# A change to a kernel

A Trainium2 kernel in raw Bass. Each change is traced through the code before it is run; then its result is given, and at the end why.

## The inputs

The reference program's inputs, by name, type and shape:

~~~text
L0_attn_x: float32 [4, 1024, 128]
L0_attn_W1: float32 [128, 256]
L0_attn_b1: float32 [256]
L0_attn_W2: float32 [128, 256]
L0_attn_b2: float32 [256]
L0_attn_conv_w: float32 [256, 4]
L0_attn_conv_b: float32 [256]
L0_attn_A_log: float32 [256, 16]
L0_attn_x_proj_w: float32 [256, 96]
L0_attn_dt_proj_w: float32 [64, 256]
L0_attn_dt_proj_b: float32 [256]
L0_attn_D_skip: float32 [256]
L0_attn_Wo: float32 [256, 128]
L0_attn_bo: float32 [128]
L0_ffn_router_w: float32 [8, 128]
L0_ffn_gate_w: float32 [8, 352, 128]
L0_ffn_up_w: float32 [8, 352, 128]
L0_ffn_down_w: float32 [8, 128, 352]
L0_c: float32 [4, 128]
L0_wmod: float32 [128, 768]
~~~

## The kernel

This version passes the check below. Parts that the changes do not touch are left out, as marked.

~~~python
from contextlib import ExitStack
import concourse.bass as bass
from concourse import mybir
fp32 = mybir.dt.float32
fp32r = mybir.dt.float32r
int32 = mybir.dt.int32
ALU = mybir.AluOpType
ACT = mybir.ActivationFunctionType
AX = mybir.AxisListType
ds = bass.ds
P = 128
BATCH, SEQ, HID = 4, 1024, 128
MLP, NSTATE, DTRANK, CONVK = 256, 16, 64, 4
EXPERTS, INTER, TOPK = 8, 352, 2
NTOK = BATCH * SEQ
HALVES = MLP // P
BANK = 512
CH = SEQ // P
SEG = SEQ // BANK
LN_EPS = 1e-5
PROJ = DTRANK + 2 * NSTATE
GAPS = 2 * NSTATE
RING, DA_SLOTS, C_SLOTS = 4, 4, 2
INNER = [(c * P, min(P, INTER - c * P)) for c in range(-(-INTER // P))]
# ... lines 25 to 27 left out
def tiles_for(rows):
    return -(-(rows * TOPK * SEQ // P + EXPERTS - 1) // XS_SLOTS) * XS_SLOTS
SHARED_TILES, LAST_TILES = tiles_for(SHARED), tiles_for(1)
TILES = SHARED_TILES + LAST_TILES
REGION = SHARED * SEQ + P
SPARE_TILES = SHARED_TILES - SHARED * TOPK * SEQ // P
MIX_STEP = SHARED_TILES + 6
TAIL_GAP = 4
DVE_PRODUCTS = (10, 12, 13, 14, 15)
def wait(eng, signal, count):
    if not (isinstance(count, int) and count <= 0):
# ... lines 39 to 45 stand in the diff
        def sb(name, shape, dt=fp32):
            return ctx.enter_context(nc.sbuf_tensor(name, shape, dt))
        def sem(name):
            return ctx.enter_context(nc.semaphore(name))
        xT = sb("xT", [P, NTOK])
# ... lines 51 to 54 left out
        pick = sb("pick", [2 * 2 * NSTATE, 2 * NSTATE], fp32r)
        w1 = sb("w1", [P, MLP])
        w2 = sb("w2", [P, MLP])
        wo = sb("wo", [P, HALVES, HID])
        xproj = sb("xproj", [P, HALVES, PROJ])
# ... lines 60 to 65 stand in the diff
        bo = sb("bo", [P, 1])
        Ddiag = sb("Ddiag", [P, HALVES, P])
        router = sb("router", [P, EXPERTS])
        cT = sb("cT", [P, BATCH])
        siluc = sb("siluc", [P, BATCH])
        mod = sb("mod", [P, 6, BATCH])
# ... lines 72 to 74 left out
        before = sb("before", [P, EXPERTS, EXPERTS])
        tile_i = sb("tile_i", [P, SHARED_TILES], int32)
        tile_f = sb("tile_f", [P, SHARED_TILES])
        lane_i = sb("lane_i", [P, 1], int32)
        lane_f = sb("lane_f", [P, 1])
        region_f = sb("region_f", [P, EXPERTS])
# ... lines 81 to 90 stand in the diff
        u = stream[:, 0:ROWW].rearrange("p (a s) -> p a s", a=HALVES)
        dd = stream[:, ROWW:].rearrange("p (r k a s) -> p r k a s", r=2, k=2, a=HALVES)
        gate = sb("gate", [P, 2, HALVES, SEQ])
        xdt = sb("xdt", [DTRANK, SEQ])
        bcs = sb("bcs", [2 * 2 * NSTATE, 2, SEQ], fp32r)
        ysb = sb("ysb", [P, CH, MLP])
        Csb = sb("Csb", [P, C_SLOTS, SEQ])
        dA = sb("dA", [P, DA_SLOTS, SEQ])
        ring = sb("ring", [P, RING, HALVES, SEQ])
# ... lines 100 to 123 left out
        shift = sb("shift", [P, SHARED * TOPK * CH * EXPERTS])
        moved = sb("moved", [P, SHARED * TOPK * CH])
        pad = sb("pad", [P, EXPERTS], int32)
        tile_row = sb("tile_row", [P, SHARED_TILES], int32)
        wsel = sb("wsel", [P, BATCH, TOPK * CH])
# ... lines 129 to 140 stand in the diff
        gate_w = stream[:, 0:EXPERTS * INTER]
        up_w = stream[:, EXPERTS * INTER:2 * EXPERTS * INTER]
        down_w = dA[:, :, :].rearrange("p r s -> p (r s)")[:, 0:NIN * EXPERTS * HID].rearrange("p (c m) -> p c m", c=NIN)
        gath = gate[:, :, :, :].rearrange("p r a s -> p (r a s)").rearrange("p (q j h) -> p q j h", j=TOPK, h=HID)
        GATH_SLOTS = 2 * ROWW // (TOPK * HID)
        def tiles_of(area, at, count, width=P):
            return area[:, at:at + count * width].rearrange("p (k h) -> p k h", k=count)
# ... lines 148 to 154 stand in the diff
            return psum[:, i * BANK:(i + n) * BANK]
        PY = bank(0, 4)
        PYc = PY.rearrange("p (c m) -> p c m", c=CH)
        PBC = [bank(4), bank(5)]
        PF = bank(6, 2)
# ... lines 160 to 166 stand in the diff
        READS = {"xproj": 3, "prefix": 2}
        loaded = {n: sem(f"load_{n}") for n in ("c", "attn", "gateup", "down")}
        loaded_x = [sem(f"loaded_x{b}") for b in range(BATCH)]
        zeroed = sem("zeroed")
        setup = sem("setup")
        siluc_ready, mod_filled, mod_step, a_exp = (sem(n) for n in ("siluc_ready", "mod_filled", "mod_step", "a_exp"))
        sq_ready = [sem(f"sq{k}_ready") for k in range(2)]
        lnv_ready = [sem(f"lnv{k}_ready") for k in range(2)]
        y0_ready = [sem(f"y0{k}_ready") for k in range(2)]
# ... lines 176 to 183 stand in the diff
        b_filled, dbu_ready, c_filled, c_copied, da_ready, scanned, prod_ready, dve_prod_ready, summed = (
            sem(n) for n in ("b_filled", "dbu_ready", "c_filled", "c_copied", "da_ready", "scanned", "prod_ready", "dve_prod_ready",
                             "summed"))
        y_out, x1_ready = sem("y_out"), sem("x1_ready")
        route, prob_exp, chosen_ready, pos_ready, pos_kept, table_written, table_cleared, rowstep, wsum, wsel_ready, place, table, group, padded = (
            sem(n) for n in ("route", "prob_exp", "chosen_ready", "pos_ready", "pos_kept", "table_written", "table_cleared", "rowstep",
                             "wsum", "wsel_ready", "place", "table", "group", "padded"))
        xs_loaded = [sem(f"xs_loaded{k}") for k in range(XS_SLOTS)]
        xt_filled, xt_read, g_filled, u_filled, tanh_ready, sg_ready, inner_ready, it_filled, it_read, o_filled, o_read = (
            sem(n) for n in ("xt_filled", "xt_read", "g_filled", "u_filled", "tanh_ready", "sg_ready", "inner_ready",
                             "it_filled", "it_read", "o_filled", "o_read"))
        ys_stored = [sem(f"ys_stored{k}") for k in range(XS_SLOTS)]
# ... lines 196 to 205 stand in the diff
        def scattered_before(eng, b):
            if isinstance(b, int):
                wait(eng, table_written, writes(b))
            else:
                eng.wait_ge(prod_ready, (b + 1) * NSTATE + 1)
# ... lines 211 to 222 left out
        def each_gap(b, work):
            for gap in range(GAPS):
                work(gap, b)
        def rows(first, inside, last, eng):
# ... lines 227 to 229 left out
            last(BATCH - 1)
# ... lines 231 to 246 left out
        def _(sp):
            sp.dma_start(cT[:, :], cT_d).then_inc(loaded["c"], 16)
            sp.dma_start(wmod, wmod_d.rearrange("h (k m) -> h k m", k=6)).then_inc(loaded["c"], 16)
            sp.dma_start(bo[:, :], bo_d).then_inc(loaded["c"], 16)
            sp.dma_start(xT[:, 0:SEQ], xT_d[:, 0:SEQ]).then_inc(loaded_x[0], 16)
            sp.dma_start(w1[:, :], w1_d).then_inc(loaded["attn"], 16)
            sp.dma_start(w2[:, :], w2_d).then_inc(loaded["attn"], 16)
            sp.dma_start(wo[:, :, :], wo_d.rearrange("(a p) m -> p a m", p=P)).then_inc(loaded["attn"], 16)
            sp.dma_start(xproj[:, :, :], xproj_d.rearrange("(a p) m -> p a m", p=P)).then_inc(loaded["attn"], 16)
# ... lines 256 to 261 stand in the diff
                sp.dma_start(xT[:, b * SEQ:(b + 1) * SEQ], xT_d[:, b * SEQ:(b + 1) * SEQ]).then_inc(loaded_x[b], 16)
            sp.wait_ge(zeroed, 1)
            for table_, first, n in ((xs_d[1], 0, LAST_TILES), (xs_d[0], EXPERTS * REGION, SPARE_TILES)):
                sp.dma_start(table_[first:first + n * P, :].rearrange("(k p) h -> p k h", p=P),
                             zeros[:, :].unsqueeze(1).to_broadcast([P, n, HID])).then_inc(table_cleared, 16)
            sp.wait_ge(summed, (BATCH - 1) * NSTATE + 1)
            sp.dma_start(gate_w, gate_d).then_inc(loaded["gateup"], 16)
            sp.dma_start(up_w, up_d).then_inc(loaded["gateup"], 16)
            sp.wait_ge(scanned, BATCH * NSTATE * HALVES)
            sp.wait_ge(table_written, writes(SHARED))
            sp.wait_ge(padded, 16 * EXPERTS)
            sp.wait_ge(group, GROUP_STEPS)
            rounds, shared_rounds = TILES // XS_SLOTS, SHARED_TILES // XS_SLOTS
            def load(i, k, shared):
                t = i * XS_SLOTS + k
                row = (sp.value_load(tile_row[0:1, ds(t, 1)], min_val=0, max_val=EXPERTS * REGION + (SPARE_TILES - 1) * P)
                       if shared else (t - SHARED_TILES) * P)
                if not isinstance(i, int) or i > 0:
                    sp.wait_ge(xt_filled, t + (1 - XS_SLOTS))
                sp.dma_start(xs[:, k, :], xs_d[1 - shared][ds(row, P), :]).then_inc(xs_loaded[k], 16)
            for k in range(XS_SLOTS):
                load(0, k, True)
            for c, (i0, k) in enumerate(INNER):
                sp.dma_start(down_w[0:k, c, :].rearrange("i (e h) -> i e h", e=EXPERTS),
                             down_d.rearrange("(e i) h -> i e h", e=EXPERTS)[i0:i0 + k, :, :]).then_inc(loaded["down"], 16)
            def store(i, k, shared):
                t = i * XS_SLOTS + k
                sp.wait_ge(o_read, t + 1)
                sp.dma_start(ys_d[1 - shared][ds((t if shared else t - SHARED_TILES) * P, P), :], ob[:, k, :]
# ... lines 291 to 294 left out
            for first, end in zip(cuts, cuts[1:]):
                if first == shared_rounds - 2:
                    sp.wait_ge(table_written, writes(BATCH))
# ... lines 298 to 304 left out
            for k in range(XS_SLOTS):
                sp.wait_ge(ys_stored[k], 16 * (TILES // XS_SLOTS))
# ... lines 307 to 371 left out
        def _(pe):
            def product(out, lhsT, rhs, start=True, stop=True):
                return nc.tensor.matmul(out, lhsT, rhs, start=start, stop=stop)
            def turn(out, block_in, start=True):
                return nc.tensor.matmul(out, block_in, ident[0:block_in.shape[0], 0:block_in.shape[0]],
                                        is_transpose=True, start=start, stop=True, skip_group_check=True)
            before_fill = [None]
            def fill(name, b, work):
                if before_fill[0]:
                    pe.wait_ge(*before_fill[0])
                work().then_inc(filled[name], 1)
                before_fill[0] = (read[name], READS.get(name, 1) * (b + 1))
            def mean(b, k):
                def work():
                    for g in range(SEG):
                        last = product(PF[:, g * BANK:(g + 1) * BANK], mean_w[:, :], xT[:, ds(b * SEQ + g * BANK, BANK)])
                    return last
                fill(f"mean{k}", b, work)
            def var(b, k):
                pe.wait_ge(sq_ready[k], b + 1)
                def work():
                    for c in range(CH):
                        last = product(PF[:, c:c + 1], sq[:, c * P:(c + 1) * P], mean_w[:, 0:1])
                    return last
                fill(f"var{k}", b, work)
            def rstd(b, k):
                pe.wait_ge(rstd_ready[k], b + 1)
                def work():
                    for c in range(CH):
                        last = turn(PF[:, c * P:(c + 1) * P], small[:, 5, c:c + 1].to_broadcast([P, P]))
                    return last
                fill(f"rstd{k}", b, work)
            def from_h(name, b, w, a):
                def work():
                    for g in range(SEG):
                        last = product(PF[:, g * BANK:(g + 1) * BANK], w[:, a * P:(a + 1) * P],
                                       hT[:, g * BANK:(g + 1) * BANK])
                    return last
                fill(f"{name}{a}", b, work)
            def front(gap, b):
# ... lines 412 to 416 left out
                            pe.wait_ge(loaded_x[row], 16)
                    mean(b, 0)
                if gap == 3:
                    var(b, 0)
                if gap == 6:
# ... lines 422 to 433 stand in the diff
                                last = product(PF[0:PROJ, g * BANK:(g + 1) * BANK], xproj[:, a, :],
                                               u[:, a, g * BANK:(g + 1) * BANK], a == 0, a == HALVES - 1)
                        return last
                    fill("xproj", b, work)
                if gap in (21, 23):
                    a = gap // 2 - 10
                    def work():
                        for g in range(SEG):
                            last = product(PF[:, g * BANK:(g + 1) * BANK], dtw[:, a * P:(a + 1) * P],
                                           xdt[:, g * BANK:(g + 1) * BANK])
                        return last
                    fill(f"dt{a}", b, work)
            def tail(gap, b):
                if gap in (4, 5):
                    a = gap - 4
                    pe.wait_ge(y_out, b + 1)
                    def work():
                        for c in range(CH):
                            last = turn(PF[:, c * P:(c + 1) * P], ysb[:, c, a * P:(a + 1) * P])
                        return last
                    fill(f"yT{a}", b, work)
                if gap == 9:
                    pe.wait_ge(read["yT1"], b + 1)
                    def work():
                        for g in range(SEG):
                            for a in range(HALVES):
                                last = product(PF[:, g * BANK:(g + 1) * BANK], wo[:, a, :],
                                               yg[:, a, g * BANK:(g + 1) * BANK], a == 0, a == HALVES - 1)
                        return last
                    fill("wo", b, work)
# ... lines 464 to 467 left out
                    var(b, 1)
                if gap == 15:
                    rstd(b, 1)
                if gap == 17:
# ... lines 472 to 484 stand in the diff
                    pe.wait_ge(chosen_ready, b + 1)
                    def work():
                        product(PF[:, 0:RW], below[:, :], both[:, :])
                        return product(PF[:, BANK:BANK + RW], ones[:, :], both[:, :])
                    fill("prefix", b, work)
            def add_state(b, n):
                wait_product(pe, b, n)
                for c in range(CH):
                    for a in range(HALVES):
                        last = turn(PYc[:, c, a * P:(a + 1) * P], ring[:, n % RING, a, c * P:(c + 1) * P], start=False)
                last.then_inc(summed, 1)
            def start_y(b):
                wait(pe, y_out, b)
# ... lines 498 to 501 left out
            def fill_row(b, row, g, out, signal, done, count):
                last_read = value(pe, count)
                pe.wait_ge(mod_step, MOD_STEPS)
                wait(pe, done, last_read)
                product(out[g], pick[:, row:row + 1].to_broadcast([2 * 2 * NSTATE, P]),
                        bcs[:, ds(b % 2, 1), g * BANK:(g + 1) * BANK].squeeze(1)).then_inc(signal, 1)
            def fill_b(b, n):
                for g in range(SEG):
                    fill_row(b, n, g, PBC, b_filled, c_copied, (b * NSTATE + n - 1) * SEG + g + 1)
            def fill_c(b, n):
# ... lines 512 to 518 stand in the diff
                    if n + 1 < NSTATE:
                        fill_b(b, n + 1)
                    elif front_b is not None:
                        fill_b(front_b, 0)
                    if n == 2:
# ... lines 524 to 535 left out
            pe.wait_ge(loaded["c"], 48)
            pe.wait_ge(siluc_ready, 1)
            for k in range(6):
                last = product(PBC[0][:, k * BATCH:(k + 1) * BATCH], wmod[:, k, :], siluc[:, :])
            last.then_inc(mod_filled, 1)
            pe.wait_ge(setup, SETUP)
            pe.wait_ge(loaded["attn"], 16 * ATTN_LOADS)
            pe.wait_ge(mod_step, MOD_STEPS)
# ... lines 544 to 548 left out
            before_fill[0] = (read["prefix"], READS["prefix"] * (BATCH - 1))
            pe.wait_ge(loaded["gateup"], 32)
# ... lines 551 to 556 left out
            def gate_up(k, par, e):
                pe.wait_ge(xt_read, k + 1)
                wait(pe, sg_ready, k - 1)
                product(PG(par)[:, 0:INTER], xsT[:, par % 2, :], gate_w[:, ds(e * INTER, INTER)]).then_inc(g_filled, 1)
                wait(pe, inner_ready, k)
                product(PU[:, 0:INTER], xsT[:, par % 2, :], up_w[:, ds(e * INTER, INTER)]).then_inc(u_filled, 1)
            def turn_inner(k, par):
                pe.wait_ge(inner_ready, k + 1)
                wait(pe, it_read, k)
                for c, (i0, w) in enumerate(INNER):
                    last = turn(PI[0:w, c * P:(c + 1) * P], inner[:, par % 2, i0:i0 + w])
                last.then_inc(it_filled, 1)
            def down(k, par, e):
# ... lines 570 to 573 left out
                for c, (i0, w) in enumerate(INNER):
                    last = product(PO, innerT[0:w, par % 2, c * P:(c + 1) * P],
                                   down_w[0:w, c, ds(e * HID, HID)], c == 0, c == NIN - 1)
                last.then_inc(o_filled, 1)
            def combine(m):
                h, rest = divmod(m, CH // SEG)
                if rest == 0 and 1 <= h <= BATCH * SEG:
                    h -= 1
                    wait(pe, mt_read, h)
                    pe.wait_ge(mixed, (h + 1) * (CH // SEG * TOPK))
                    for c in range(CH // SEG):
                        last = turn(PM[:, c * P:(c + 1) * P], mix[:, h % SEG * (CH // SEG) + c, :])
                    last.then_inc(mt_filled, 1)
            def tile(k, par, rnd):
# ... lines 588 to 592 left out
                if not static or k + 1 < TILES:
# ... lines 594 to 596 left out
                    wait(pe, xt_read, k + 1)
                    turn(PX, xs[:, slot, :]).then_inc(xt_filled, 1)
# ... lines 599 to 608 left out
            turn(PX, xs[:, 0, :]).then_inc(xt_filled, 1)
            tile_schedule(pe, tile, tail, combine)
        @block.scalar
        def _(act):
            def square(b, k):
                act.wait_ge(read[f"mean{k}"], b + 1)
                nc.scalar.activation(sq, xc, ACT.Square).then_inc(sq_ready[k], 1)
            def rsqrt_seed(b, k):
                act.wait_ge(read[f"var{k}"], b + 1)
                nc.scalar.activation(small[:, 1, :], small[:, 0, :], ACT.Ln).then_inc(lnv_ready[k], 1)
                act.wait_ge(lnv_ready[k], b + 1)
                nc.scalar.activation(small[:, 2, :], small[:, 1, :], ACT.Exp, scale=-0.5).then_inc(y0_ready[k], 1)
            def modulate(b, k):
# ... lines 622 to 628 stand in the diff
                if gap == 2:
                    square(b, 0)
                if gap == 4:
# ... lines 632 to 664 stand in the diff
                if gap in (22, 24):
                    a = gap // 2 - 11
                    act.wait_ge(filled[f"dt{a}"], b + 1)
                    nc.scalar.activation(v_sb[:, a, :], PF, ACT.Identity, bias=cols[:, 3, a:a + 1]
                                         ).then_inc(read[f"dt{a}"], 1)
                if gap in (23, 25):
                    a = gap // 2 - 11
                    act.wait_ge(read[f"dt{a}"], b + 1)
                    nc.scalar.activation(e_sb[:, a, :], v_sb[:, a, :], ACT.Abs).then_inc(av_ready, 1)
                    act.wait_ge(av_ready, b * HALVES + a + 1)
                    nc.scalar.activation(e_sb[:, a, :], e_sb[:, a, :], ACT.Exp, scale=-1.0).then_inc(e_ready, 1)
                if gap in (24, 26):
                    a = gap // 2 - 12
                    act.wait_ge(e_ready, b * HALVES + a + 1)
                    nc.scalar.activation(w_sb[:, a, :], e_sb[:, a, :], ACT.Identity, bias=1.0).then_inc(w_ready, 1)
# ... lines 680 to 683 left out
            def tail(gap, b):
# ... lines 685 to 687 left out
                if gap == 9:
                    count = value(act, b + 1)
                    act.wait_ge(mod_step, MOD_STEPS)
                    act.wait_ge(filled["wo"], count)
                    nc.scalar.activation(o_sb, PF, ACT.Identity, scale=gahalf[:, ds(b, 1)], bias=gabo[:, ds(b, 1)]
                                         ).then_inc(read["wo"], 1)
# ... lines 694 to 702 left out
                if gap == 19:
                    act.wait_ge(filled["rows"], b + 1)
                    act.wait_ge(table_cleared, 16 * 2)
                    scattered_before(act, b)
                    nc.scalar.copy(h2r[:, :, :].rearrange("p c h -> p (c h)"), PF).then_inc(read["rows"], 1)
# ... lines 708 to 712 left out
            def decays(b, n):
                for a in range(HALVES):
# ... lines 715 to 720 left out
                    nc.scalar.activation(dA[:, (n * HALVES + a) % DA_SLOTS, :].unsqueeze(1),
                                         dd[:, ds(b % 2, 1), 0, a, :], ACT.Exp,
                                         scale=A[:, a, n:n + 1]).then_inc(da_ready, 1)
# ... lines 724 to 738 left out
            act.wait_ge(loaded["attn"], 16 * ATTN_LOADS)
            nc.scalar.activation(A[:, :, :], A[:, :, :], ACT.Exp).then_inc(a_exp, 1)
            act.wait_ge(mod_step, MOD_STEPS)
# ... lines 742 to 746 left out
            def tile(k, par, rnd):
                static = isinstance(k, int)
                if not static or k < TILES:
                    act.wait_ge(g_filled, k + 1)
                    wait(act, sg_ready, k - 1)
                    nc.scalar.activation(th[:, par % 2, :], PG(par)[:, 0:INTER], ACT.Tanh, scale=0.5
                                         ).then_inc(tanh_ready, 1)
                if not static or 0 <= k - 1 < TILES:
                    act.wait_ge(it_filled, k)
                    wait(act, o_filled, k - 2)
                    nc.scalar.copy(innerT[:, (par - 1) % 2, :], PI[:, 0:NIN * P]).then_inc(it_read, 1)
            def combine(m):
                h, rest = divmod(m - 3, CH // SEG)
                if rest == 0 and 1 <= h <= BATCH * SEG:
                    act.wait_ge(mt_read, h)
                    cut = slice((h - 1) * BANK, h * BANK)
                    act.dma_start(outT_d[:, cut], xT[:, cut]).then_inc(stored, 16)
            tile_schedule(act, tile, tail, combine)
            act.wait_ge(stored, 16 * BATCH * SEG)
        @block.vector
        def _(dve):
            V = nc.vector
            def center(b, k):
                dve.wait_ge(filled[f"mean{k}"], b + 1)
                V.tensor_tensor(xc, xT[:, ds(b * SEQ, SEQ)], PF, ALU.subtract).then_inc(read[f"mean{k}"], 1)
            def variance(b, k):
                dve.wait_ge(filled[f"var{k}"], b + 1)
                V.tensor_scalar(small[:, 0, :], PF[:, 0:CH], LN_EPS, None, ALU.add).then_inc(read[f"var{k}"], 1)
            def rsqrt(b, k):
                dve.wait_ge(y0_ready[k], b + 1)
                V.tensor_tensor(small[:, 3, :], small[:, 0, :], small[:, 2, :], ALU.mult).then_inc(newton[k], 1)
                dve.wait_ge(newton[k], b * 3 + 1)
                V.tensor_tensor(small[:, 4, :], small[:, 3, :], small[:, 2, :], ALU.mult).then_inc(newton[k], 1)
                dve.wait_ge(newton[k], b * 3 + 2)
                V.tensor_scalar(small[:, 3, :], small[:, 4, :], -0.5, 1.5, ALU.mult, ALU.add).then_inc(newton[k], 1)
                dve.wait_ge(newton[k], b * 3 + 3)
                V.tensor_tensor(small[:, 5, :], small[:, 3, :], small[:, 2, :], ALU.mult).then_inc(rstd_ready[k], 1)
# ... lines 784 to 793 stand in the diff
                    center(b, 0)
                if gap == 4:
                    variance(b, 0)
                if gap == 6:
# ... lines 798 to 813 stand in the diff
                    V.tensor_copy(bcs[0:2 * NSTATE, ds(par, 1), :], rows_in).then_inc(read["xproj"], 1)
                    dve.wait_ge(read["xproj"], b * 3 + 2)
                    V.tensor_tensor(bcs[2 * NSTATE:4 * NSTATE, ds(par, 1), :], rows_in,
                                    bcs[0:2 * NSTATE, ds(par, 1), :].bitcast(fp32), ALU.subtract
                                    ).then_inc(read["xproj"], 1)
                half_of = {27: (lost, 0), 28: (lost, 1), 29: (log_part, 0), 30: (log_part, 1)}
                if gap in half_of:
                    work, a = half_of[gap]
                    work(b, a)
                if gap == 31:
                    dve.wait_ge(delta_ready, (b + 1) * HALVES)
                    for a in range(HALVES):
                        V.tensor_tensor(dd[:, ds(par, 1), 1, a, :], dd[:, ds(par, 1), 0, a, :], u[:, a, :].unsqueeze(1),
                                        ALU.mult).then_inc(du_ready, 1)
            def lost(b, a):
                count = b * HALVES + a + 1
                dve.wait_ge(w_ready, count)
                V.scalar_tensor_tensor(e_sb[:, a, :], w_sb[:, a, :], 1.0, e_sb[:, a, :], ALU.subtract, ALU.subtract
                                       ).then_inc(lost_ready, 1)
                dve.wait_ge(lost_ready, count)
                V.scalar_tensor_tensor(v_sb[:, a, :], v_sb[:, a, :], 0.0, e_sb[:, a, :], ALU.max, ALU.subtract
                                       ).then_inc(softplus_step, 1)
            def log_part(b, a):
                count = b * HALVES + a + 1
                dve.wait_ge(lw_ready, count)
                V.scalar_tensor_tensor(lw_sb[:, a, :], w_sb[:, a, :], 1.0, lw_sb[:, a, :], ALU.is_gt, ALU.mult
# ... lines 840 to 842 left out
                V.tensor_tensor(dd[:, ds(b % 2, 1), 0, a, :], v_sb[:, a, :].unsqueeze(1), lw_sb[:, a, :].unsqueeze(1),
                                ALU.add).then_inc(delta_ready, 1)
            def per_chunk(v):
                return v.unsqueeze(2).to_broadcast([P, CH, EXPERTS])
            def by_expert(v, n=CH):
                return v.rearrange("p (c e) -> p c e", e=EXPERTS)
            def tail(gap, b):
# ... lines 850 to 854 left out
                if gap in (5, 6):
                    a = gap - 5
                    dve.wait_ge(filled[f"yT{a}"], b + 1)
                    V.scalar_tensor_tensor(yg[:, a, :].unsqueeze(1), gate[:, ds(b % 2, 1), a, :], 1.0, PF.unsqueeze(1),
                                           ALU.add, ALU.mult).then_inc(read[f"yT{a}"], 1)
# ... lines 860 to 913 left out
            def positions(b):
                last = isinstance(b, int) and b == BATCH - 1
# ... lines 916 to 993 left out
            def scan(b, tail_b, front_b):
                dve.wait_ge(du_ready, (b + 1) * HALVES)
                for n in range(NSTATE):
                    step = b * NSTATE + n
                    wait(dve, summed, step - RING + 1)
                    for g in range(SEG):
                        cut = slice(g * BANK, (g + 1) * BANK)
                        dve.wait_ge(b_filled, step * SEG + g + 1)
# ... lines 1002 to 1005 left out
                    dve.wait_ge(dbu_ready, (step + 1) * SEG)
                    for a in range(HALVES):
                        dve.wait_ge(da_ready, step * HALVES + a + 1)
                        V.tensor_tensor_scan(ring[:, n % RING, a, :], dA[:, (n * HALVES + a) % DA_SLOTS, :],
                                             ring[:, n % RING, a, :], 0.0, ALU.mult, ALU.add).then_inc(scanned, 1)
                    if on_dve(b, n):
                        dve.wait_ge(scanned, (step + 1) * HALVES)
                        dve.wait_ge(c_copied, (step + 1) * SEG)
                        V.tensor_tensor(ring[:, n % RING], ring[:, n % RING],
                                        Csb[:, n % C_SLOTS, :].unsqueeze(1).to_broadcast([P, HALVES, SEQ]), ALU.mult
                                        ).then_inc(dve_prod_ready, 1)
                    gap_work(2 * n + 1, tail_b, front_b)
            V.memset(mean_w[:, :], 1.0 / HID).then_inc(mod_step, 1)
            V.memset(sums[:, :, :, :], 0.0).then_inc(mod_step, 1)
            V.memset(half[:, :], 0.5).then_inc(mod_step, 1)
            dve.wait_ge(setup, SETUP)
            V.tensor_tensor(pick[:, :], ident[0:4 * NSTATE, 0:2 * NSTATE], ident[0:4 * NSTATE, 2 * NSTATE:4 * NSTATE],
                            ALU.add).then_inc(mod_step, 1)
            V.tensor_copy(tile_f[:, :], tile_i[:, :]).then_inc(mod_step, 1)
            V.tensor_copy(lane_f[:, :], lane_i[:, :]).then_inc(mod_step, 1)
            V.tensor_scalar(region_f[:, :], tile_i[:, 0:EXPERTS], float(REGION), None, ALU.mult).then_inc(mod_step, 1)
            V.tensor_scalar(starts[:, :], tile_i[:, 0:EXPERTS], float(REGION), None, ALU.mult).then_inc(mod_step, 1)
            dve.wait_ge(mod_filled, 1)
            V.tensor_copy(mod[:, :, :], PBC[0][:, 0:6 * BATCH].rearrange("p (k b) -> p k b", k=6)).then_inc(mod_step, 1)
            dve.wait_ge(mod_step, 9)
            gates = mod[:, 2:6:3, :]
            V.tensor_scalar(modt[:, :, :], gates, -1.0, 0.25, ALU.mult, ALU.max).then_inc(mod_step, 1)
            dve.wait_ge(mod_step, 10)
            V.tensor_tensor(modt[:, :, :], modt[:, :, :], gates, ALU.max).then_inc(mod_step, 1)
            V.tensor_scalar(mod[:, 1:5:3, :], mod[:, 1:5:3, :], 1.0, None, ALU.add).then_inc(mod_step, 1)
            dve.wait_ge(mod_step, 12)
            V.tensor_scalar(gates, gates, 0.0, 2.0, ALU.is_ge, ALU.mult).then_inc(mod_step, 1)
            dve.wait_ge(mod_step, 13)
            V.scalar_tensor_tensor(gates, gates, -1.0, modt[:, :, :], ALU.add, ALU.mult).then_inc(mod_step, 1)
            dve.wait_ge(mod_step, 14)
            V.tensor_scalar(gabo[:, :], mod[:, 2, :], bo[:, 0:1], None, ALU.mult).then_inc(mod_step, 1)
            V.tensor_scalar(gahalf[:, :], mod[:, 2, :], 0.5, None, ALU.mult).then_inc(mod_step, 1)
            dve.wait_ge(loaded["attn"], 16 * ATTN_LOADS)
# ... lines 1044 to 1049 stand in the diff
            each_gap(0, front)
            rows(lambda b: scan(b, None, b + 1), lambda b: scan(b, b - 1, b + 1), lambda b: scan(b, b - 1, None), dve)
            def turned(k, par):
                dve.wait_ge(xt_filled, k + 1)
                wait(dve, u_filled, k - 1)
                V.tensor_copy(xsT[:, par % 2, :], PX).then_inc(xt_read, 1)
            def tile(k, par, rnd):
# ... lines 1057 to 1059 left out
                if not static or 0 <= k - 3 < TILES:
                    slot = (par - 3) % XS_SLOTS
                    dve.wait_ge(o_filled, k - 2)
                    wait(dve, ys_stored[slot], 16 * (rnd + (-1 if par < 3 else 0)))
                    V.tensor_copy(ob[:, slot, :], PO).then_inc(o_read, 1)
                if not static or k < TILES:
                    dve.wait_ge(tanh_ready, k + 1)
                    wait(dve, inner_ready, k - 1)
                    V.scalar_tensor_tensor(sg[:, par % 2, :], th[:, par % 2, :], 1.0, PG(par)[:, 0:INTER], ALU.add, ALU.mult
# ... lines 1069 to 1071 left out
                    wait(dve, it_filled, k - 1)
                    V.tensor_tensor(inner[:, par % 2, :], sg[:, par % 2, :], PU[:, 0:INTER], ALU.mult).then_inc(inner_ready, 1)
            def combine(m):
                b, c = divmod(m, CH)
                if b < BATCH:
                    wait(dve, mt_filled, (m - CH) // (CH // SEG) + 1)
                    dve.wait_ge(gathered[m % GATH_SLOTS], 16 * TOPK * (m // GATH_SLOTS + 1))
                    V.tensor_scalar(mix[:, c, :], gath[:, m % GATH_SLOTS, 0, :], wsel[:, b, c:c + 1], None, ALU.mult
                                    ).then_inc(mixed, 1)
                    dve.wait_ge(mixed, 2 * m + 1)
                    V.scalar_tensor_tensor(mix[:, c, :], gath[:, m % GATH_SLOTS, 1, :], wsel[:, b, CH + c:CH + c + 1],
                                           mix[:, c, :], ALU.mult, ALU.add).then_inc(mixed, 1)
                h, rest = divmod(m - 1, CH // SEG)
                if rest == 0 and 1 <= h <= BATCH * SEG:
                    h -= 1
                    cut = slice(h * BANK, (h + 1) * BANK)
                    dve.wait_ge(mt_filled, h + 1)
                    V.scalar_tensor_tensor(xT[:, cut], PM, mod[:, 5, h // SEG:h // SEG + 1], xT[:, cut], ALU.mult, ALU.add
# ... lines 1090 to 1092 left out
def kernel(**inputs):
# ... lines 1094 to 1096 left out
    from concourse.bass_utils import run_bass_kernel_spmd
    a = {k: np.asarray(v) for k, v in inputs.items()}
    at, ff = "L0_attn_", "L0_ffn_"
    columns = np.stack([a[at + k].reshape(HALVES, P) for k in ("b1", "b2", "conv_b", "dt_proj_b", "D_skip")])
    arrays = {
# ... lines 1102 to 1107 stand in the diff
        "up": a[ff + "up_w"].reshape(EXPERTS * INTER, HID).T,
        "down": a[ff + "down_w"].transpose(0, 2, 1).reshape(EXPERTS * INTER, HID),
        "cT": a["L0_c"].T, "wmod": a["L0_wmod"],
    }
    arrays = {f"in_{k}": np.ascontiguousarray(v) for k, v in arrays.items()}
# ... lines 1113 to 1119 left out
    adaln_kernel(nc, *args, out, token_tables, result_tables)
    r = run_bass_kernel_spmd(nc, [arrays], core_ids=[0])
    return np.ascontiguousarray(np.asarray(r.results[0]["out_T"]).T).reshape(BATCH, SEQ, HID)
~~~

## The check

Each version is built for the chip and then run in the instruction-level simulator with its race detector on. The run must end, and the outputs must be finite and agree with the reference within bounds. A version can fail by a data race, a semaphore race, a deadlock, NaN or inf, wrong values, a read of memory that it has not written, or a refusal by the build. The simulator fills memory that was never written with NaN and refuses most reads of bytes that still belong to an earlier tile.

## Change 1, to the kernel above

~~~diff
--- before.py
+++ after.py
@@ -39,7 +39,7 @@
         eng.wait_ge(signal, count)
 def value(eng, count):
     return count if isinstance(count, int) else eng.snap(eng.to_reg(count))
-def adaln_kernel(nc, xT_d, w1_d, w2_d, wo_d, xproj_d, dtw_d, alog_d, conv_d, cols_d, bo_d, router_d,
+def adaln_kernel(nc, xT_d, w1_d, w2_d, wo_d, xproj_d, dtw_d, alog_d, conv_d, taps_d, cols_d, bo_d, router_d,
                  gate_d, up_d, down_d, cT_d, wmod_d, outT_d, xs_d, ys_d):
     ctx = ExitStack()
     with ctx:
@@ -60,6 +60,8 @@
         dtw = sb("dtw", [DTRANK, MLP])
         A = sb("A", [P, HALVES, NSTATE])
         conv = sb("conv", [P, HALVES, CONVK])
+        w1k = sb("w1k", [P, CONVK, MLP])
+        edge = sb("edge", [P, HALVES, CONVK])
         cols = sb("cols", [P, 5, HALVES])
         b2half = sb("b2half", [P, HALVES])
         half = sb("half", [P, 1])
@@ -81,10 +83,10 @@
         zeros = sb("zeros", [P, HID])
         xcsq = sb("xcsq", [P, 2, SEQ])
         xc, sq = xcsq[:, 0, :], xcsq[:, 1, :]
-        hT = sb("hT", [P, SEQ])
+        hpad = sb("hpad", [P, CONVK - 1 + SEQ])
+        hT = hpad[:, CONVK - 1:]
         h2r = sb("h2r", [P, CH, HID])
-        PADW = SEQ + P
-        ubm = sb("ubm", [P, HALVES * PADW])
+        em = sb("em", [P, 3 * 2 * INTER])
         z = sb("z", [P, HALVES, SEQ])
         ROWW = HALVES * SEQ
         stream = sb("stream", [P, ROWW + 2 * 2 * ROWW])
@@ -129,12 +131,11 @@
         past = sb("past", [P, SHARED_TILES * EXPERTS])
         expert_f = sb("expert_f", [P, SHARED_TILES])
         expert = sb("expert", [P, TILES], int32)
-        ubv = ubm[:, :].rearrange("p (a s) -> p a s", a=HALVES)
-        ub, ubpad = ubv[:, :, P - CONVK + 1:], ubv[:, :, P - CONVK + 1:P]
+        hT2 = em[:, 0:SEQ]
         yg = z
         o_sb = sq
         v_sb = z
-        e_sb = ubm[:, 0:HALVES * SEQ].rearrange("p (a s) -> p a s", a=HALVES)
+        e_sb = em[:, 0:HALVES * SEQ].rearrange("p (a s) -> p a s", a=HALVES)
         w_sb = ysb[:, :, :].rearrange("p c m -> p (c m)").rearrange("p (a s) -> p a s", a=HALVES)
         lw_sb = xcsq
         wmod = ring[:, 0, 0, 0:6 * P].rearrange("p (k m) -> p k m", k=6)
@@ -148,7 +149,7 @@
         odd = stream[:, 3 * ROWW:]
         xs, xsT, ob = tiles_of(odd, 0, XS_SLOTS), tiles_of(odd, 4 * P, 2), tiles_of(odd, 6 * P, XS_SLOTS)
         innerT = tiles_of(odd, 10 * P, 2, NIN * P)
-        th, sg, inner = (tiles_of(ubm, 2 * k * INTER, 2, INTER) for k in range(3))
+        th, sg, inner = (tiles_of(em, 2 * k * INTER, 2, INTER) for k in range(3))
         mix = xc.rearrange("p (c h) -> p c h", h=HID)
         psum = ctx.enter_context(nc.psum_tensor("psum", [P, 8 * BANK], fp32))
         def bank(i, n=1):
@@ -160,7 +161,7 @@
         PX, PU, PI, PO, PM = bank(0)[:, 0:P], bank(3), bank(4), bank(5)[:, 0:P], bank(7)
         def PG(k):
             return bank(1 + k % 2)
-        PIECES = ["mean0", "var0", "rstd0", "yT0", "yT1", "wo", "u0", "u1", "mean1", "gate0", "gate1", "var1",
+        PIECES = ["mean0", "var0", "rstd0", "yT0", "yT1", "wo", "u00", "u01", "u10", "u11", "mean1", "gate0", "gate1", "var1",
                   "rstd1", "logit", "rows", "xproj", "dt0", "dt1", "prefix"]
         filled = {n: sem(f"{n}_filled") for n in PIECES}
         read = {n: sem(f"{n}_read") for n in PIECES}
@@ -176,8 +177,7 @@
         newton = [sem(f"newton{k}") for k in range(2)]
         rstd_ready = [sem(f"rstd{k}_ready") for k in range(2)]
         h_ready = [sem(f"h{k}_ready") for k in range(2)]
-        pad_clear, conv_step = sem("pad_clear"), [sem(f"conv_step{a}") for a in range(HALVES)]
-        tanhz_ready, u_ready = sem("tanhz_ready"), sem("u_ready")
+        edge_ready, u_ready = sem("edge_ready"), sem("u_ready")
         av_ready, e_ready, lw_ready, w_ready, lost_ready, log_ready, softplus_step, delta_ready, du_ready = (
             sem(n) for n in ("av_ready", "e_ready", "lw_ready", "w_ready", "lost_ready", "log_ready", "softplus_step", "delta_ready",
                              "du_ready"))
@@ -196,10 +196,10 @@
         gathered = [sem(f"gathered{k}") for k in range(GATH_SLOTS)]
         mixed, mt_filled, mt_read, stored = (
             sem(n) for n in ("mixed", "mt_filled", "mt_read", "stored"))
-        ATTN_LOADS = 9
+        ATTN_LOADS = 10
         SETUP = 9
         PAD_STEP, GROUP_STEPS = 1, 20
-        MOD_STEPS = 20
+        MOD_STEPS = 28
         block = ctx.enter_context(nc.Block())
         def writes(b):
             return 16 * b * TOPK * CH
@@ -256,6 +256,8 @@
             sp.dma_start(dtw[:, :], dtw_d).then_inc(loaded["attn"], 16)
             sp.dma_start(A[:, :, :], alog_d.rearrange("(a p) m -> p a m", p=P)).then_inc(loaded["attn"], 16)
             sp.dma_start(conv[:, :, :], conv_d.rearrange("(a p) m -> p a m", p=P)).then_inc(loaded["attn"], 16)
+            sp.dma_start(w1k[:, :, :].rearrange("p k m -> p (k m)"), taps_d.to_broadcast([P, CONVK * MLP])
+                         ).then_inc(loaded["attn"], 16)
             sp.dma_start(cols[:, :, :], cols_d.rearrange("p (k a) -> p k a", k=5)).then_inc(loaded["attn"], 16)
             sp.dma_start(router[:, :], router_d).then_inc(loaded["attn"], 16)
             for b in range(1, BATCH):
@@ -422,12 +424,18 @@
                     rstd(b, 0)
                 if gap == 8:
                     pe.wait_ge(h_ready[0], b + 1)
-                if gap in (8, 10):
-                    from_h("u", b, w1, gap // 2 - 4)
-                if gap in (12, 14):
-                    from_h("gate", b, w2, gap // 2 - 6)
+                if gap in (8, 10, 12, 14):
+                    a, g = divmod(gap // 2 - 4, SEG)
+                    def work():
+                        for k in range(CONVK):
+                            last = product(PF[:, g * BANK:(g + 1) * BANK], w1k[:, k, a * P:(a + 1) * P],
+                                           hpad[:, g * BANK + k:(g + 1) * BANK + k], k == 0, k == CONVK - 1)
+                        return last
+                    fill(f"u{a}{g}", b, work)
+                if gap in (16, 24):
+                    from_h("gate", b, w2, gap // 8 - 2)
                 if gap == 19:
-                    pe.wait_ge(u_ready, b + 1)
+                    pe.wait_ge(u_ready, (b + 1) * HALVES)
                     def work():
                         for g in range(SEG):
                             for a in range(HALVES):
@@ -472,13 +480,13 @@
                     pe.wait_ge(h_ready[1], b + 1)
                     def work():
                         for c in range(CH):
-                            last = product(PF[:, c * EXPERTS:(c + 1) * EXPERTS], hT[:, c * P:(c + 1) * P], router[:, :])
+                            last = product(PF[:, c * EXPERTS:(c + 1) * EXPERTS], hT2[:, c * P:(c + 1) * P], router[:, :])
                         return last
                     fill("logit", b, work)
                 if gap == 18:
                     def work():
                         for c in range(CH):
-                            last = turn(PF[:, c * P:(c + 1) * P], hT[:, c * P:(c + 1) * P])
+                            last = turn(PF[:, c * P:(c + 1) * P], hT2[:, c * P:(c + 1) * P])
                         return last
                     fill("rows", b, work)
                 if gap == 22:
@@ -512,7 +520,7 @@
                 for g in range(SEG):
                     fill_row(b, NSTATE + n, g, PBC, c_filled, dbu_ready, (b * NSTATE + n) * SEG + g + 1)
             def scan(b, tail_b, front_b):
-                before_fill[0] = (read["dt1"], b + 1)
+                before_fill[0] = (read["gate1"], b + 1)
                 for n in range(NSTATE):
                     fill_c(b, n)
                     gap_work(2 * n, tail_b, front_b)
@@ -622,7 +630,7 @@
                 count = value(act, b + 1)
                 act.wait_ge(mod_step, MOD_STEPS)
                 act.wait_ge(read[f"rstd{k}"], count)
-                nc.scalar.activation(hT[:, :], xc, ACT.Identity, scale=mod[:, 3 * k + 1, ds(b, 1)],
+                nc.scalar.activation(hT2 if k else hT, xc, ACT.Identity, scale=mod[:, 3 * k + 1, ds(b, 1)],
                                      bias=mod[:, 3 * k, ds(b, 1)]).then_inc(h_ready[k], 1)
             def front(gap, b):
                 par = b % 2
@@ -632,33 +640,27 @@
                     rsqrt_seed(b, 0)
                 if gap == 7:
                     modulate(b, 0)
-                if gap in (9, 11):
-                    a = gap // 2 - 4
-                    act.wait_ge(filled[f"u{a}"], b + 1)
-                    nc.scalar.activation(ub[:, a, CONVK - 1:], PF, ACT.Identity, bias=cols[:, 0, a:a + 1]
-                                         ).then_inc(read[f"u{a}"], 1)
-                if gap in (11, 13):
-                    a = gap // 2 - 5
-                    act.wait_ge(pad_clear, b + 1)
-                    act.wait_ge(read[f"u{a}"], b + 1)
-                    wait(act, filled["wo"], b - 1)
-                    nc.scalar.activation(z[:, a, :], ub[:, a, 0:SEQ], ACT.Identity, scale=conv[:, a, 0:1],
-                                         bias=cols[:, 2, a:a + 1]).then_inc(conv_step[a], 1)
-                if gap in (13, 15):
-                    a = gap // 2 - 6
+                if gap in (9, 11, 13, 15):
+                    a, g = divmod(gap // 2 - 4, SEG)
+                    act.wait_ge(filled[f"u{a}{g}"], b + 1)
+                    for t in range(0 if g == 0 else CONVK - 1, CONVK):
+                        end = (g + 1) * BANK if t == CONVK - 1 else t + 1
+                        cut = slice(max(t, g * BANK), end)
+                        last = nc.scalar.activation(u[:, a, cut], PF[:, cut], ACT.Tanh, scale=0.5,
+                                                    bias=edge[:, a, t:t + 1])
+                    last.then_inc(read[f"u{a}{g}"], 1)
+                if gap in (12, 16):
+                    a = gap // 4 - 3
+                    act.wait_ge(read[f"u{a}1"], b + 1)
+                    nc.scalar.activation(u[:, a, :], u[:, a, :], ACT.Identity, scale=0.5, bias=half[:, 0:1]
+                                         ).then_inc(u_ready, 1)
+                if gap in (17, 25):
+                    a = gap // 8 - 2
                     count = value(act, b + 1)
                     act.wait_ge(mod_step, MOD_STEPS)
                     act.wait_ge(filled[f"gate{a}"], count)
                     nc.scalar.activation(gate[:, ds(par, 1), a, :], PF.unsqueeze(1), ACT.Tanh, scale=0.5,
                                          bias=b2half[:, a:a + 1]).then_inc(read[f"gate{a}"], 1)
-                if gap == 17:
-                    for a in range(HALVES):
-                        act.wait_ge(conv_step[a], (b + 1) * CONVK)
-                    nc.scalar.activation(u[:, :, :], z[:, :, :], ACT.Tanh, scale=0.5).then_inc(tanhz_ready, 1)
-                if gap == 18:
-                    act.wait_ge(tanhz_ready, b + 1)
-                    nc.scalar.activation(u[:, :, :], u[:, :, :], ACT.Identity, scale=0.5, bias=half[:, 0:1]
-                                         ).then_inc(u_ready, 1)
                 if gap == 20:
                     act.wait_ge(filled["xproj"], b + 1)
                     nc.scalar.copy(xdt[:, :], PF[0:DTRANK, :]).then_inc(read["xproj"], 1)
@@ -784,10 +786,6 @@
             def normalise(b, k):
                 dve.wait_ge(filled[f"rstd{k}"], b + 1)
                 V.tensor_tensor(xc, xc, PF, ALU.mult).then_inc(read[f"rstd{k}"], 1)
-            def tap(b, a, k):
-                dve.wait_ge(conv_step[a], b * CONVK + k)
-                V.scalar_tensor_tensor(z[:, a, :], ub[:, a, k:k + SEQ], conv[:, a, k:k + 1], z[:, a, :],
-                                       ALU.mult, ALU.add).then_inc(conv_step[a], 1)
             def front(gap, b):
                 par = b % 2
                 if gap == 2:
@@ -798,16 +796,6 @@
                     rsqrt(b, 0)
                 if gap == 7:
                     normalise(b, 0)
-                if gap == 8:
-                    V.memset(ubpad, 0.0).then_inc(pad_clear, 1)
-                if gap == 13:
-                    tap(b, 0, 1)
-                    tap(b, 0, 2)
-                if gap == 14:
-                    tap(b, 1, 1)
-                    tap(b, 0, 3)
-                if gap in (15, 16):
-                    tap(b, 1, gap - 13)
                 if gap == 20:
                     rows_in = PF[DTRANK:PROJ, :].unsqueeze(1)
                     dve.wait_ge(filled["xproj"], b + 1)
@@ -1044,6 +1032,21 @@
             for a in range(HALVES):
                 V.tensor_scalar(Ddiag[:, a, :], ident[:, :], cols[:, 4, a:a + 1], None, ALU.mult).then_inc(mod_step, 1)
             V.tensor_scalar(b2half[:, :], cols[:, 1, :], 0.5, None, ALU.mult).then_inc(mod_step, 1)
+            V.tensor_tensor(w1k[:, :, :], w1k[:, :, :], w1[:, :].unsqueeze(1).to_broadcast([P, CONVK, MLP]), ALU.mult
+                            ).then_inc(mod_step, 1)
+            V.memset(hpad[:, 0:CONVK - 1], 0.0).then_inc(mod_step, 1)
+            V.tensor_copy(edge[:, :, 0:1], conv[:, :, CONVK - 1:]).then_inc(mod_step, 1)
+            done = MOD_STEPS - 6
+            for t in range(1, CONVK):
+                dve.wait_ge(mod_step, done + t)
+                V.tensor_tensor(edge[:, :, t:t + 1], edge[:, :, t - 1:t], conv[:, :, CONVK - 1 - t:CONVK - t], ALU.add
+                                ).then_inc(mod_step, 1)
+            dve.wait_ge(mod_step, MOD_STEPS - 2)
+            for a in range(HALVES):
+                V.tensor_scalar(edge[:, a, :], edge[:, a, :], cols[:, 0, a:a + 1], cols[:, 2, a:a + 1], ALU.mult, ALU.add
+                                ).then_inc(edge_ready, 1)
+            dve.wait_ge(edge_ready, HALVES)
+            V.tensor_scalar(edge[:, :, :], edge[:, :, :], 0.5, None, ALU.mult).then_inc(mod_step, 1)
             dve.wait_ge(a_exp, 1)
             V.tensor_scalar(A[:, :, :], A[:, :, :], -1.0, None, ALU.mult).then_inc(mod_step, 1)
             dve.wait_ge(mod_step, MOD_STEPS)
@@ -1102,6 +1105,7 @@
         "xT": a[at + "x"].reshape(NTOK, HID).T,
         "w1": a[at + "W1"], "w2": a[at + "W2"], "wo": a[at + "Wo"],
         "xproj": a[at + "x_proj_w"], "dtw": a[at + "dt_proj_w"], "alog": a[at + "A_log"], "conv": a[at + "conv_w"],
+        "taps": a[at + "conv_w"].T.reshape(1, CONVK * MLP),
         "cols": columns.transpose(2, 0, 1).reshape(P, 5 * HALVES), "bo": a[at + "bo"].reshape(P, 1),
         "router": a[ff + "router_w"].T,
         "gate": a[ff + "gate_w"].reshape(EXPERTS * INTER, HID).T,
~~~

### Trace

1. Diff inventory, in order.
   - Signature: adds `taps_d`.
   - SBUF: adds `w1k` [P,4,256] and `edge` [P,2,4]. `hT` becomes a view of `hpad` [P,1027]. `ubm` becomes `em` [P,2112].
   - Aliases: `hT2 = em[:, 0:SEQ]`; `e_sb`, `th`, `sg` and `inner` now lie in `em`.
   - `PIECES`: `u0,u1` become `u00,u01,u10,u11`.
   - Semaphores: `pad_clear`, `conv_step` and `tanhz_ready` go; `edge_ready` comes.
   - Constants: `ATTN_LOADS` 9 to 10, `MOD_STEPS` 20 to 28.
   - SP: one more load, of `w1k`.
   - PE front: the convolution becomes four accumulating matmuls per (a, g); gates move to gaps 16 and 24; xproj waits for `u_ready` at `(b + 1) * HALVES`. Tail reads `hT2`. Scan starts from `read["gate1"]`.
   - ACT: modulate picks `hT2` or `hT`; tanh straight from PF; affine at gaps 12 and 16; gate reads at 17 and 25.
   - DVE: taps and pad memset leave; setup gains the `w1k` product, the `hpad` memset and the `edge` chain.
   - Host: adds `taps`.

2. Load count. The printed loads on `attn` are w1, w2, wo, xproj, dtw, A, conv, cols and router, which makes 9. The new `w1k` load makes 10, equal to `ATTN_LOADS = 10`. DVE's `dve.wait_ge(loaded["attn"], 16 * ATTN_LOADS)` waits for 160, the full sum, before it touches `w1k`, `conv` or `cols`.

3. Sizes. `em` holds 3*2*352 = 2112 elements; `e_sb` needs 2048 and `hT2` needs 1024. The three tile areas start at 0, 704 and 1408 and each is 704 wide, ending at 2112. Growth is 4096 + 32 + 12 - 768 = 3372 bytes per partition; the full total cannot be formed from the printed lines.

4. Does `mod_step` reach its new constant? Count the increments that DVE issues, in code order.
   - `mean_w`, `sums`, `half`: 1, 2, 3.
   - `pick` 4, `tile_f` 5, `lane_f` 6, `region_f` 7, `starts` 8.
   - `mod` copy 9, which agrees with `dve.wait_ge(mod_step, 9)`.
   - `modt` 10, which agrees with the wait for 10.
   - `modt` max 11 and `mod` plus one 12, which agrees with the wait for 12.
   - `gates` 13 and 14, each followed by its own wait.
   - `gabo` 15, `gahalf` 16.
   - `Ddiag` twice (HALVES = 2): 17, 18. `b2half` 19.
   In the old text the negation of `A` was 20, equal to the old `MOD_STEPS = 20`. The old lines 1044 to 1049 are exactly the six context lines of that hunk, so no further setup line hides there.

5. New increments after 19: the `w1k` product 20, the `hpad` memset 21, the `edge` copy 22. Then `done = MOD_STEPS - 6` = 28 - 6 = 22. For t = 1 the loop issues `dve.wait_ge(mod_step, done + t)`, a wait for 23. Only 22 increments lie ahead of it on DVE. The 23rd is the `tensor_tensor` that stands behind this very wait.

6. Could another engine supply the missing one? The exact waits for 9, 10, 12, 13 and 14 use only DVE's own increments, and the old total of 20 is met by DVE alone. An increment from a left-out line would have let those waits pass one early in the passing version. The diff adds no `mod_step` increment outside DVE. `edge_ready` takes the two scale steps, so they do not count.

7. Is the loop count perhaps misread? `range(1, CONVK)` with CONVK = 4 gives t = 1, 2, 3, three increments. The final `edge` halving gives one and `A` gives one. The sum is 19 + 3 + 3 + 1 + 1 = 27. With 27, `done` would be 21, the t = 1 wait would be 22 (the copy done), and `MOD_STEPS - 2` would be 25, the last add. All three offsets fit 27 and none fits 28. So 28 is one too many, and DVE stops at the first pass of the loop.

8. What follows that stop? DVE runs its queue in order, so the `A` negation and `each_gap(0, front)` are never issued. PE stands at `pe.wait_ge(mod_step, MOD_STEPS)` and ACT at `act.wait_ge(mod_step, MOD_STEPS)`, both for 28. SP reaches `sp.wait_ge(summed, ...)` and stays. No data-dependent branch lets any of them through.

9. Remaining places, operand legality. `edge[:, a, :]` takes two [P,1] fp32 scalars from `cols`, all operands starting at partition 0. The shifted moving operand `hpad[:, g * BANK + k:(g + 1) * BANK + k]` ends at 1024 + 3 = 1027, inside the tensor; its address is a multiple of 4. Output is 512 fp32, one bank, and `start` is true only at k = 0, so each bank has a single group.

10. Edge columns. For g = 0, t = 0, 1, 2 cover columns 0, 1, 2 and t = 3 covers 3:512; for g = 1, t = 3 covers 512:1024. Every column of `u` is written once per half. Column 0 sees only the last tap's bias, `edge` at t = 0 holding conv[3], and t = 3 holds the sum of all four, which suits zero padding.

11. Could `hT2` collide with `e_sb`? ACT writes `e_sb` from gap 23; PE's last read of `hT2` is the rows fill at gap 18, and ACT waits for `filled["rows"]` at gap 19. That wait orders the overwrite.

12. Fill order. Front's last fill is now `gate1` at gap 24, after `dt1` at 23, so `before_fill[0] = (read["gate1"], b + 1)` names the right predecessor. `u_ready` rises twice per row, at gaps 12 and 16, matching `(b + 1) * HALVES`.

13. Weighing. The convolution rewrite holds in the places traced. The setup chain does not: DVE waits for `mod_step` 23 when only 22 can arrive, on every schedule and before the first row. Nothing printed shows a build refusal or a race ahead of it. The forecast is a deadlock in setup.

Verdict before the run: it deadlocks (chance of passing: 3 in 100).

### Result

The version deadlocked.

~~~text
DeadlockException: Deadlock detected!
simulate(): machine quiescent with 12 timeline(s) still parked — deadlock:
  Core 0: DVE waits for an instruction of its own.
  The program has branches, so an instruction said to be still to come may never run.
  Core 0: DVE is stuck at I-8123 (TensorTensor, kernel.py:1042): mod_step (Sem154) is 22 and must be >= 23. DVE I-8123 (TensorTensor, kernel.py:1042) would add 1, but DVE is stuck at it; 4 more instructions would add to it.
  Core 0: SP is stuck at I-73 (DMACopy, kernel.py:270): summed (Sem187) is 0 and must be >= 49. PE I-1373 (Matmult, kernel.py:378) would add 1, but comes 137 instructions after I-1203, where PE is stuck; 47 more instructions would add to it.
  Core 0: PE is stuck at I-1203 (EventSemaphore, just before kernel.py:376): mod_step (Sem154) is 22 and must be >= 28. DVE I-8123 (TensorTensor, kernel.py:1042) would add 1, but DVE is 
~~~

## Trying a fix

Steps 5 and 7 found it: DVE's I-8123 is the loop's first add, waiting for `mod_step` 23 at 22, and it is itself the 23rd increment. PE's wait for 28 is downstream. The total must be 27; correcting `MOD_STEPS` also corrects `done` and `MOD_STEPS - 2`.

~~~diff
--- before.py
+++ after.py
@@ -200,5 +200,5 @@
         SETUP = 9
         PAD_STEP, GROUP_STEPS = 1, 20
-        MOD_STEPS = 28
+        MOD_STEPS = 27
         block = ctx.enter_context(nc.Block())
         def writes(b):
~~~

With 27, the loop waits for 22, 23 and 24, the scale steps for 25, halving `edge` gives 26 and negating `A` gives 27. Every wait then has its increments ahead of it. No storage is added. The remaining risk is a fault first reached in the rows: the several activations behind one `read` increment, or an alias of `em` in a left-out line. The traced orders hold, so a pass is likely. Chance of passing: 84 in 100.

The patched version failed with a data race.

~~~text
RaceCondition: Single-core race (core 0)
WRITE(em) without proper synchronization with prior op WRITE(em) which is Activation instruction #427, but this WRITE is only synchronized with Activation instructions through #425.
Prior Instruction I-7802 : ACT Activation wait:S[rstd1_read]>=4 out=[dt.float32@em_set:[[2112, 128], [1, 1024]]] in=[dt.float32@xcsq_set:[[2048, 128], [1, 1024]], dt.float32@mod_set+15:[[24, 128], [1, 1]], dt.float32@mod_set+19:[[24, 128], [1, 1]], 0] func=ActivationFunctionType.Identity  update:S[h1_ready]++1
Current Instruction I-7805 : ACT Activation wait:S[sg_ready]>=11 out=[dt.float32@em_set:[[2112, 128], [1, 352]]] in=[dt.float32@psum_set+512:[[4096, 128], [1, 352]], 0, 0.5, 0] func=ActivationFunctionType.Tanh  update:S[tanh_ready]++1
~~~

### A second try, on top of the first

The count fault is gone; the run now reaches the tiles and shows a second fault that it hid. Prior I-7802 is `modulate(b, 1)` of row 3 (`rstd1_read` >= 4): it writes 1024 columns of `em` from column 0. Current I-7805 is the tile `Tanh`, waiting for `sg_ready` >= 11, so k = 12: it writes `th`, columns 0 to 351 of `em`. `tile_schedule` takes both `tail` and `tile`, so the last tail runs among tiles that own `em`. The line `hT2 = em[:, 0:SEQ]` set this off; formerly that tail wrote a separate `hT`. A wait alone would order the writes but still destroy tile or row data. `hT2` needs columns idle from its write at gap 16 through the rows fill at gap 18. `sq` has the width, and PE's `var1` fill has read it before `read["rstd1"]` admits the write. `hT` holds the front's rows until `gate1`.

~~~diff
--- before.py
+++ after.py
@@ -132,5 +132,5 @@
         expert_f = sb("expert_f", [P, SHARED_TILES])
         expert = sb("expert", [P, TILES], int32)
-        hT2 = em[:, 0:SEQ]
+        hT2 = sq
         yg = z
         o_sb = sq
~~~

`square`, `var1` and `rstd1` chain the old contents of `sq` to the new write, and ACT's wait for `filled["rows"]` precedes later writes of `sq`. `mix` uses only `xc`, and `lw_sb` likely starts after gap 24, where its input `w_sb` starts. No count or space changes. A left-out alias of `sq`, or another fault later in the tiles, remains possible, but the traced lifetimes favour a pass. Chance of passing: 86 in 100.

The patched version passed the check.

The run confirms both mends together: setup completes and the last tail no longer overwrites tile data. The patched version was not run on a chip. It cures the second fault by separate storage, adding no wait, and keeps the whole convolution change. The pass supports but does not isolate the guess at left-out lines that `lw_sb` starts after gap 24. No further place to mend shows in the printed lines.

## Why change 1 failed

The first rule comes from the code and the message: an in-order queue cannot pass a wait whose missing increment stands behind it. Before the change `MOD_STEPS` equalled the increments DVE issued, and no setup wait was derived from it by subtraction. The Trainium skill's debugging page lists an unsatisfiable set of semaphore waits as a cause of hangs, so a chip would hang too.

The second rule is that an alias must be free of every user of its bytes through the whole lifetime of the value, in the last row's phase as well. The row's `hT2` must survive from `modulate` to the logit and rows fills, while tiles write `th` and `sg` over the same columns 0 to 1023 of `em`. Before the change these lines were protected by storage: the tail wrote `hT`, a tensor apart from `ubm`, which held `th`, `sg` and `inner`. Ordering one write after the other would not by itself have kept both values.

The trace in hindsight. The forecast of a deadlock in setup was right, and steps 4 to 7 decided it. With the count mended, the first try's run showed a second fault.

Step 11 is incomplete, and that is where the second fault lay. It tests `hT2` in `em` only against `e_sb`, though `th` (columns 0 to 703) and `sg` (704 to 1407) also overlap columns 0 to 1023, and `tile_schedule(pe, tile, tail, combine)` takes `tail` as well. The race message shows the last row's tail running among the tiles. The trace named no second fault, and step 13 found the convolution rewrite to hold in the places traced.

The halt in setup settled nothing about steps 10 to 12. The patched version passed with those lines as they were, apart from the place of `hT2`. Step 3 rightly left the space total open; the version was built and simulated.

To carry over. When setup steps are added to a counted semaphore and its total is a constant from which other waits are derived, recount every increment in issue order. Check that each wait asks for no more than the increments that can arrive while it is still waiting: on the queue that issues them, those ahead of the wait, and from other engines, those that do not themselves depend on the wait. When a value moves into shared storage, compare its lifetime with every alias of those bytes, in each phase in which its code can run.
